# LayerNorm normalisation moved from the Vector engine to GpSimd, and the layer-0 similarity normalisation fused with its gamma and beta

A Trainium2 kernel in raw Bass, reviewed for correctness before it was run.

## The reference

~~~python
import numpy as np
import jax
import jax.numpy as jnp
def _softmax(x, axis=-1):
    return jax.nn.softmax(x, axis=axis)
def _gelu(x):
    return jax.nn.gelu(x, approximate=True)
def _silu(x):
    return jax.nn.silu(x)
def _sigmoid(x):
    return jax.nn.sigmoid(x)
def _layernorm(x, axis=-1, eps=1e-05):
    m = jnp.mean(x, axis=axis, keepdims=True)
    v = jnp.var(x, axis=axis, keepdims=True)
    return (x - m) / jnp.sqrt(v + eps)
def _scatter_add(tgt, idx, src, axis=0):
    return tgt.at[idx].add(src)
def _segment_sum(src, seg, n):
    return jax.ops.segment_sum(src, seg, n)
kernel_name = 'mk_xattn_ffn_d2_seqx_r8_cf616a'
def setup_inputs(seed: int=0):
    np.random.seed(seed)
    _w = jnp.asarray
    def _rec_inputs():
        import jax
        import jax.numpy as jnp
        _rk = jax.random.key(seed)
        x = -7.109e-05 + 0.9999 * jax.random.normal(jax.random.fold_in(_rk, 1), (4, 256, 256), jnp.float32)
        _lenS = 256 - jax.random.randint(jax.random.fold_in(_rk, 7), (4,), 0, max(1, 256 // 4) + 1, jnp.int32)
        _lenS2 = 256 - jax.random.randint(jax.random.fold_in(_rk, 8), (4,), 0, max(1, 256 // 4) + 1, jnp.int32)
        _ctx_512P = jax.random.normal(jax.random.fold_in(_rk, 11), (4, 16, 64), jnp.float32)
        _ctx_512c = jax.random.dirichlet(jax.random.fold_in(_rk, 511), 0.3 * jnp.ones((16,), jnp.float32), (4, 256))
        _ctx_512t = jnp.einsum('bsk,bkd->bsd', _ctx_512c, _ctx_512P)
        _ctx_512t = _ctx_512t * jax.lax.rsqrt(jnp.mean(jnp.square(_ctx_512t)) + 1e-12) * 0.953939
        ctx_512 = 2.81802e-05 + 1.00001 * (_ctx_512t + 0.3 * jax.random.normal(jax.random.fold_in(_rk, 611), (4, 256, 64), jnp.float32))
        return (x, ctx_512)
    x, ctx_512 = _rec_inputs()
    def _L0_xattn_setup():
        import jax, jax.numpy as jnp
        import numpy as np
        EPS = 1e-06
        IMAGE_DIMS = 256
        key = jax.random.key(seed)
        k1, k2, k3 = jax.random.split(key, 3)
        B, I, J, D = (16, 256, 256, 64)
        p = jax.random.normal(k1, (B, I, J), dtype=jnp.float32)
        k_v = jax.random.normal(k2, (B, J, D), dtype=jnp.float32)
        W_k = jax.random.normal(k3, (D, D), dtype=jnp.float32) * (1.0 / np.sqrt(D))
        b_k = jnp.zeros((D,), dtype=jnp.float32)
        ln_gamma = jnp.ones((J,), dtype=jnp.float32)
        ln_beta = jnp.zeros((J,), dtype=jnp.float32)
        return {'p': p, 'k_v': k_v, 'W_k': W_k, 'b_k': b_k, 'ln_gamma': ln_gamma, 'ln_beta': ln_beta}
    _L0_xattn_all = _L0_xattn_setup()
    _L0_xattn_in = {k: v for k, v in _L0_xattn_all.items() if k in ('W_k', 'b_k', 'ln_gamma', 'ln_beta')}
    del _L0_xattn_all
    def _L0_ffn_setup():
        import jax, jax.numpy as jnp
        import numpy as np
        def _sparsify_2to4(h):
            B, S, I = h.shape
            g = h.reshape(B, S, I // 4, 4)
            a = jnp.abs(g)
            _, idx = jax.lax.top_k(a, 2)
            pos = jnp.arange(4)
            mask = (pos == idx[..., 0:1]) | (pos == idx[..., 1:2])
            return (g * mask.astype(g.dtype)).reshape(B, S, I)
        key = jax.random.key(seed)
        k1, k2, k3, k4 = jax.random.split(key, 4)
        B, S, H, I = (4, 256, 256, 1024)
        x = jax.random.normal(k1, (B, S, H), dtype=jnp.float32)
        w_gate = jax.random.normal(k2, (H, I), dtype=jnp.float32) / np.sqrt(H)
        w_up = jax.random.normal(k3, (H, I), dtype=jnp.float32) / np.sqrt(H)
        w_down = jax.random.normal(k4, (I, H), dtype=jnp.float32) / np.sqrt(I)
        return {'x': x, 'w_gate': w_gate, 'w_up': w_up, 'w_down': w_down}
    _L0_ffn_all = _L0_ffn_setup()
    _L0_ffn_in = {k: v for k, v in _L0_ffn_all.items() if k in ('w_gate', 'w_up', 'w_down')}
    del _L0_ffn_all
    def _L1_xattn_setup():
        import jax, jax.numpy as jnp
        import numpy as np
        B, S, L = (2, 128, 128)
        DIM_Q, H, K, D_C, D_CQ, R = (256, 16, 128, 64, 192, 64)
        def _rope_tables(seq_len, dim, dtype):
            inv_freq = 1.0 / 10000.0 ** (jnp.arange(0, dim, 2, dtype=dtype) / dim)
            t = jnp.arange(seq_len, dtype=dtype)
            freqs = t[:, None] * inv_freq[None, :]
            sin = jnp.repeat(jnp.sin(freqs), 2, axis=-1)
            cos = jnp.repeat(jnp.cos(freqs), 2, axis=-1)
            return (sin, cos)
        def _rotate_half(x):
            h = x.shape[-1] // 2
            return jnp.concatenate([-x[..., h:], x[..., :h]], axis=-1)
        key = jax.random.key(seed)
        ks = jax.random.split(key, 8)
        s_in = 1.0 / np.sqrt(DIM_Q)
        s_k = 1.0 / np.sqrt(K)
        s_cq = 1.0 / np.sqrt(D_CQ)
        s_c = 1.0 / np.sqrt(D_C)
        return {'hidden_q': jax.random.normal(ks[0], (B, S, DIM_Q), jnp.float32), 'kv_c': jax.random.normal(ks[1], (B, L, D_C), jnp.float32), 'Wq': jax.random.normal(ks[2], (H * K, DIM_Q), jnp.float32) * s_in, 'w_kc_q': jax.random.normal(ks[3], (H, K, D_CQ), jnp.float32) * s_k, 'w_kc_kv': jax.random.normal(ks[4], (H, K, D_C), jnp.float32) * s_k, 'W_qr': jax.random.normal(ks[5], (H, D_CQ, R), jnp.float32) * s_cq / np.sqrt(R), 'W_kr': jax.random.normal(ks[6], (H, D_C, R), jnp.float32) * s_c, 'Wo': jax.random.normal(ks[7], (DIM_Q, H * K), jnp.float32) * s_k}
    _L1_xattn_all = _L1_xattn_setup()
    _L1_xattn_in = {k: v for k, v in _L1_xattn_all.items() if k in ('Wq', 'w_kc_q', 'w_kc_kv', 'W_qr', 'W_kr', 'Wo')}
    del _L1_xattn_all
    def _L1_ffn_setup():
        import jax, jax.numpy as jnp
        import numpy as np
        TOP_K = 8
        NUM_GROUPS = 8
        key = jax.random.key(seed)
        ks = jax.random.split(key, 6)
        T_B, T_S, H, I, E, G = (1, 256, 256, 96, 32, NUM_GROUPS)
        hidden_states = jax.random.normal(ks[0], (T_B, T_S, H), dtype=jnp.float32)
        gate_weight = jax.random.normal(ks[1], (E, H), dtype=jnp.float32) * 0.02
        gate_up_proj = jax.random.normal(ks[2], (E, 2 * I, H), dtype=jnp.float32) * 0.02
        down_proj = jax.random.normal(ks[3], (E, H, I), dtype=jnp.float32) * 0.02
        merge_groups = jax.random.randint(ks[4], (E,), 0, G, dtype=jnp.int64)
        merge_groups = merge_groups.at[:G].set(jnp.arange(G, dtype=jnp.int64))
        dominant_experts = jax.random.randint(ks[5], (G,), 0, E, dtype=jnp.int64)
        return {'hidden_states': hidden_states, 'gate_weight': gate_weight, 'gate_up_proj': gate_up_proj, 'down_proj': down_proj, 'merge_groups': merge_groups, 'dominant_experts': dominant_experts}
    _L1_ffn_all = _L1_ffn_setup()
    _L1_ffn_in = {k: v for k, v in _L1_ffn_all.items() if k in ('gate_weight', 'gate_up_proj', 'down_proj', 'merge_groups', 'dominant_experts')}
    del _L1_ffn_all
    return {'x': x, 'ctx_512': ctx_512, 'L0_xattn_W_k': _L0_xattn_in['W_k'], 'L0_xattn_b_k': _L0_xattn_in['b_k'], 'L0_xattn_ln_gamma': _L0_xattn_in['ln_gamma'], 'L0_xattn_ln_beta': _L0_xattn_in['ln_beta'], 'L0_ffn_w_gate': _L0_ffn_in['w_gate'], 'L0_ffn_w_up': _L0_ffn_in['w_up'], 'L0_ffn_w_down': _L0_ffn_in['w_down'], 'L1_xattn_Wq': _L1_xattn_in['Wq'], 'L1_xattn_w_kc_q': _L1_xattn_in['w_kc_q'], 'L1_xattn_w_kc_kv': _L1_xattn_in['w_kc_kv'], 'L1_xattn_W_qr': _L1_xattn_in['W_qr'], 'L1_xattn_W_kr': _L1_xattn_in['W_kr'], 'L1_xattn_Wo': _L1_xattn_in['Wo'], 'L1_ffn_gate_weight': _L1_ffn_in['gate_weight'], 'L1_ffn_gate_up_proj': _L1_ffn_in['gate_up_proj'], 'L1_ffn_down_proj': _L1_ffn_in['down_proj'], 'L1_ffn_merge_groups': _L1_ffn_in['merge_groups'], 'L1_ffn_dominant_experts': _L1_ffn_in['dominant_experts']}
def reference(x, ctx_512, L0_xattn_W_k, L0_xattn_b_k, L0_xattn_ln_gamma, L0_xattn_ln_beta, L0_ffn_w_gate, L0_ffn_w_up, L0_ffn_w_down, L1_xattn_Wq, L1_xattn_w_kc_q, L1_xattn_w_kc_kv, L1_xattn_W_qr, L1_xattn_W_kr, L1_xattn_Wo, L1_ffn_gate_weight, L1_ffn_gate_up_proj, L1_ffn_down_proj, L1_ffn_merge_groups, L1_ffn_dominant_experts):
    import jax
    import jax.numpy as jnp
    def _L0_xattn_ref(p, k_v, W_k, b_k, ln_gamma, ln_beta):
        import jax, jax.numpy as jnp
        import numpy as np
        EPS = 1e-06
        IMAGE_DIMS = 256
        kv = k_v @ W_k.T + b_k
        out = jnp.einsum('bij,bjd->bid', p, kv)
        scale = IMAGE_DIMS ** (-0.5)
        sim = jnp.einsum('bid,bjd->bij', out, kv) * scale
        mu = jnp.mean(sim, axis=-1, keepdims=True)
        var = jnp.var(sim, axis=-1, keepdims=True)
        sim = (sim - mu) * jax.lax.rsqrt(var + EPS) * ln_gamma + ln_beta
        attn = jax.nn.softmax(sim, axis=-1)
        return attn
    def _L0_ffn_ref(x, w_gate, w_up, w_down):
        import jax, jax.numpy as jnp
        import numpy as np
        def _sparsify_2to4(h):
            B, S, I = h.shape
            g = h.reshape(B, S, I // 4, 4)
            a = jnp.abs(g)
            _, idx = jax.lax.top_k(a, 2)
            pos = jnp.arange(4)
            mask = (pos == idx[..., 0:1]) | (pos == idx[..., 1:2])
            return (g * mask.astype(g.dtype)).reshape(B, S, I)
        h = jax.nn.silu(jnp.einsum('bsh,hi->bsi', x, w_gate)) * jnp.einsum('bsh,hi->bsi', x, w_up)
        h_sparse = _sparsify_2to4(h)
        return jnp.einsum('bsi,ih->bsh', h_sparse, w_down)
    def _L1_xattn_ref(hidden_q, kv_c, Wq, w_kc_q, w_kc_kv, W_qr, W_kr, Wo):
        import jax, jax.numpy as jnp
        import numpy as np
        B, S, L = (2, 128, 128)
        DIM_Q, H, K, D_C, D_CQ, R = (256, 16, 128, 64, 192, 64)
        def _rope_tables(seq_len, dim, dtype):
            inv_freq = 1.0 / 10000.0 ** (jnp.arange(0, dim, 2, dtype=dtype) / dim)
            t = jnp.arange(seq_len, dtype=dtype)
            freqs = t[:, None] * inv_freq[None, :]
            sin = jnp.repeat(jnp.sin(freqs), 2, axis=-1)
            cos = jnp.repeat(jnp.cos(freqs), 2, axis=-1)
            return (sin, cos)
        def _rotate_half(x):
            h = x.shape[-1] // 2
            return jnp.concatenate([-x[..., h:], x[..., :h]], axis=-1)
        b, s, _ = hidden_q.shape
        l = kv_c.shape[1]
        q_hk = (hidden_q @ Wq.T).reshape(b, s, H, K)
        q_big = jnp.einsum('bshk,hkq->bshq', q_hk, w_kc_q)
        sin, cos = _rope_tables(l, D_C, kv_c.dtype)
        kv_rope = kv_c * cos[None] + _rotate_half(kv_c) * sin[None]
        q_r = jnp.einsum('bshq,hqr->bhsr', q_big, W_qr)
        k_r = jnp.einsum('bld,hdr->bhlr', kv_rope, W_kr)
        scores = jnp.einsum('bhsr,bhlr->bhsl', q_r, k_r)
        attn = jax.nn.softmax(scores, axis=-1)
        ctx_c = jnp.einsum('bhsl,bld->bhsd', attn, kv_rope)
        ctx_lat = jnp.einsum('bhsd,hkd->bshk', ctx_c, w_kc_kv)
        out = ctx_lat.reshape(b, s, H * K) @ Wo.T
        return out
    def _L1_ffn_ref(hidden_states, gate_weight, gate_up_proj, down_proj, merge_groups, dominant_experts):
        import jax, jax.numpy as jnp
        import numpy as np
        TOP_K = 8
        NUM_GROUPS = 8
        B, S, H = hidden_states.shape
        G = dominant_experts.shape[0]
        x = hidden_states.reshape(-1, H)
        logits = jnp.einsum('th,eh->te', x, gate_weight)
        probs = jax.nn.softmax(logits.astype(jnp.float32), axis=-1).astype(logits.dtype)
        top_val, top_idx = jax.lax.top_k(probs, TOP_K)
        top_val = top_val / jnp.sum(top_val, axis=-1, keepdims=True)
        sel_group = merge_groups[top_idx]
        onehot = jax.nn.one_hot(sel_group, G, dtype=top_val.dtype)
        w_tg = jnp.einsum('tk,tkg->tg', top_val, onehot)
        gu = gate_up_proj[dominant_experts]
        dn = down_proj[dominant_experts]
        h = jnp.einsum('th,goh->tgo', x, gu)
        gate, up = jnp.split(h, 2, axis=-1)
        act = jax.nn.silu(gate) * up
        y = jnp.einsum('tgi,ghi->tgh', act, dn)
        out = jnp.einsum('tg,tgh->th', w_tg, y)
        return out.reshape(B, S, H)
    x = x + _L0_xattn_ref(_layernorm(x, axis=-1), ctx_512, L0_xattn_W_k, L0_xattn_b_k, L0_xattn_ln_gamma, L0_xattn_ln_beta)
    x = x + _L0_ffn_ref(_layernorm(x, axis=-1), L0_ffn_w_gate, L0_ffn_w_up, L0_ffn_w_down)
    x = x + _L1_xattn_ref(_layernorm(x, axis=-1), ctx_512, L1_xattn_Wq, L1_xattn_w_kc_q, L1_xattn_w_kc_kv, L1_xattn_W_qr, L1_xattn_W_kr, L1_xattn_Wo)
    x = x + _L1_ffn_ref(_layernorm(x, axis=-1), L1_ffn_gate_weight, L1_ffn_gate_up_proj, L1_ffn_down_proj, L1_ffn_merge_groups, L1_ffn_dominant_experts)
    return x
_drawn_inputs = setup_inputs
def setup_inputs(seed=0):
    import zlib
    import numpy as np
    out = dict(_drawn_inputs(seed))
    spreads = {'L0_xattn_b_k': (0.0, 0.8),
     'L0_xattn_ln_gamma': (1.0, 0.6),
     'L0_xattn_ln_beta': (0.0, 0.8)}
    factors = {'L0_xattn_W_k': 8.0,
     'L1_ffn_gate_weight': 8.0,
     'L1_ffn_gate_up_proj': 8.0,
     'L1_ffn_down_proj': 8.0}
    for name, (base, spread) in spreads.items():
        noise = np.random.default_rng([zlib.crc32(name.encode()), seed]).standard_normal(out[name].shape)
        drawn = base * np.exp(spread * noise) if base else spread * noise
        out[name] = jnp.asarray(drawn.astype(out[name].dtype))
    for name, factor in factors.items():
        out[name] = (out[name] * factor).astype(out[name].dtype)
    return out
~~~

## The kernel before

This version passed the check below.

Parts that the change does not touch are left out, as marked.

~~~python
from contextlib import ExitStack
import numpy as np
import concourse.bass as bass
from concourse import mybir
P = 128
NB = 4
S = 256
TT = 2
D = 256
DC = 64
FFN = 1024
NH = 16
HK = 128
DQ = 192
NP = NH // 2
NE = 32
NG = 8
EI = 96
GC = NG * EI
WM = NE + 2 * GC
UNITS = NB * 8
STEPS = UNITS + 6
LN_STEPS = {9: 11, 17: 12, 25: 13}
OUT_STEPS = {11: [(0, 0)], 13: [(0, 1)], 19: [(1, 0)], 21: [(1, 1)], 27: [(2, 0)], 29: [(2, 1)],
             35: [(3, 0), (3, 1)]}
LN_EPS = 1e-5
W_ORDER = (0, 2, 1, 3)
SIM_EPS = 1e-6 * D
ALU = mybir.AluOpType
ACT = mybir.ActivationFunctionType
AX = mybir.AxisListType
# ... lines 32 to 35 left out
def two_layers(nc, ins, out):
    with ExitStack() as ctx:
        def sb(name, shape, dt=F32, stack=ctx):
            return stack.enter_context(nc.sbuf_tensor(name, shape, dt))
        def sem(name):
            return ctx.enter_context(nc.semaphore(name))
# ... lines 42 to 58 left out
        X = sb("X", [P, NB * TT, D])
        XN = sb("XN", [P, TT, D])
        XH = sb("XH", [P, 2, 2, S], F32R)
        XL = sb("XL", [P, 2, 2, S], F32R)
        WH = sb("WH", [P, 2 * 2 * FFN], F32R)
        WL = sb("WL", [P, 2 * 2 * FFN], F32R)
        MH = sb("MH", [P, 2, NH * DC], F32R)
        ML = sb("ML", [P, 2, NH * DC], F32R)
        NN = sb("NN", [P, NP, D])
        KRH = sb("KRH", [P, NB * S], F32R)
        KRL = sb("KRL", [P, NB * S], F32R)
        KVN = sb("KVN", [P, NB * TT, DC])
        ident = sb("ident", [P, P])
        st6 = sb("st6", [P, TT, 6])
        st6s = sb("st6s", [P, TT, 6])
        mv = sb("mv", [P, 2, TT, 2])
        mvs = sb("mvs", [P, 2, TT, 2])
        var_eps = sb("var_eps", [P, TT])
        rstd = sb("rstd", [P, 2, TT])
        rstds = sb("rstds", [P, 2, TT])
        half = sb("half", [P, TT])
        negmax = sb("negmax", [P, 4, 4])
        rowsum = sb("rowsum", [P, 4, 4])
# ... lines 82 to 98 left out
                      ("hb3", [P, 4, S], F32), ("ab", [P, 4, S], F32), ("g1", [P, 2, S], BF16),
                      ("g2", [P, 2, S], BF16), ("g3", [P, 2, S], BF16), ("e2", [P, 2, S], BF16),
                      ("f2", [P, 2, S], BF16), ("wins", [P, 4, S], BF16)],
                     [("stageM", [P, 2, WM], F32), ("sg0", [P, 2, 384], F32), ("sg1", [P, 2, 384], F32),
                      ("act0", [P, GC], F32), ("act1", [P, GC], F32),
                      ("actT0", [P, 6, P], F32), ("actT1", [P, 6, P], F32)])
        r5 = overlay([("krB", [P, NP, P], F32), ("kckv", [P, NH, DC], F32)],
                     [("wd", [P, 8, D], F32)],
                     [("dnT", [P, 6, D], F32)])
        r6 = overlay([("simn", [P, TT, S], F32), ("gamma", [P, S], F32), ("beta", [P, S], F32), ("outS", [P, S], F32R)],
                     [("onehot", [P, NG, NE], F32), ("pgrp", [P, NG, NE], F32),
                      ("prob", [P, 2, NE], F32), ("left", [P, NE], F32), ("psel", [P, NE], F32)])
        WkA = sb("WkA", [P, P])
        mx8 = sb("mx8", [P, 8])
        rneg = sb("rneg", [P, 1])
        top8 = sb("top8", [P, 8])
        wsum = sb("wsum", [P, NG])
        tsum = sb("tsum", [P, 1])
        trcp = sb("trcp", [P, 1])
        wtg = sb("wtg", [P, NG])
        simn, gamma, beta, outS = (r6[k] for k in ("simn", "gamma", "beta", "outS"))
        onehot, pgrp, prob, left, psel = (r6[k] for k in ("onehot", "pgrp", "prob", "left", "psel"))
        wq, kcq, qr = r1["wq"], r1["kcq"], r1["qr"]
        qS = [r1["qS0"], r1["qS1"]]
        woT, ctxT = r2["woT"], [r2["ctx0"], r2["ctx1"]]
        ctxA, KTH, KTL, KVH, KVL, lat = (r3[k] for k in ("ctxA", "KTH", "KTL", "KVH", "KVL", "lat"))
        Pb, PT = [r3["P0"], r3["P1"]], [r3["PT0"], r3["PT1"]]
        stage = r4["stage"]
        kT, kTrot, cosT, sinT, kN, kNrot, cosN, sinN = (
            r3[k] for k in ("kT", "kTrot", "cosT", "sinT", "kN", "kNrot", "cosN", "sinN"))
        Esb = r4["Esb"]
        hb = [r4[f"hb{i}"] for i in range(4)]
        ab, g1, g2, g3, e2, f2, wins = (r4[k] for k in ("ab", "g1", "g2", "g3", "e2", "f2", "wins"))
        stageM, sg, actb, actT = r4["stageM"], [r4["sg0"], r4["sg1"]], [r4["act0"], r4["act1"]], [r4["actT0"], r4["actT1"]]
        krB, kckv, wd, dnT = r5["krB"], r5["kckv"], r5["wd"], r5["dnT"]
        bank = ctx.enter_context(nc.psum_tensor("bank", [P, 8, 512], F32))
        ld_x = [sem(f"ld_x{b}") for b in range(NB)]
        ld_kv, ld_gb, ld_rope, ld_wgu, ld_wd, ld_moe, ld_dn, ld_idx, ld_id = (
            sem(f"ld_{k}") for k in ("kv", "gb", "rope", "wgu", "wd", "moe", "dn", "idx", "id"))
        ld_fold = [sem(f"ld_fold{c}") for c in range(4)]
        q0_low = sem("q0_low")
        stored = sem("stored")
        dve_step, pool_step = sem("dve_step"), sem("pool_step")
        ln_stats, ln_rstd, ln_norm, ln_T, ln_hi = (sem(k) for k in ("ln_stats", "ln_rstd", "ln_norm", "ln_T", "ln_hi"))
        ln_lo = sem("ln_lo")
        x_done = sem("x_done")
        kvT_ready, kvT_hi, kvT_lo, kv_ready, kv_hi, kv_lo = (
            sem(k) for k in ("kvT_ready", "kvT_hi", "kvT_lo", "kv_ready", "kv_hi", "kv_lo"))
        out_ready, out_hi, out_lo, sim_ready, sim_stats, sim_rstd, sim_max, sim_exp = (
            sem(k) for k in ("out_ready", "out_hi", "out_lo", "sim_ready", "sim_stats", "sim_rstd", "sim_max", "sim_exp"))
        fD, fD_out, fE, fE_out, fM, fM_hi, fM_lo, fN, fN_out = (
            sem(k) for k in ("fD", "fD_out", "fE", "fE_out", "fM", "fM_hi", "fM_lo", "fN", "fN_out"))
        w_hi, w_lo, ffn_G, ffn_U, ffn_silu, ffn_h, ffn_abs, ffn_cmp, ffn_hs, ffn_D = (
            sem(k) for k in ("w_hi", "w_lo", "ffn_G", "ffn_U", "ffn_silu", "ffn_h", "ffn_abs", "ffn_cmp", "ffn_hs", "ffn_D"))
        q_ready, q_hi, sc_ready, sc_max, p_exp, p_rcp, p_norm, pt_ready, pt_out0, pt_out1, pv_ready, ctx_out, o_ready, o_out, q_lo, rope_done = (
            sem(k) for k in ("q_ready", "q_hi", "sc_ready", "sc_max", "p_exp", "p_rcp", "p_norm", "pt_ready",
                             "pt_out0", "pt_out1", "pv_ready", "ctx_out", "o_ready", "o_out", "q_lo", "rope_done"))
        m_hi, m_lo, g_ready, u_ready, r_max, r_exp, m_silu, m_act, at_ready, at_out, dn_ready, x_out = (
            sem(k) for k in ("m_hi", "m_lo", "g_ready", "u_ready", "r_max", "r_exp", "m_silu", "m_act",
                             "at_ready", "at_out", "dn_ready", "x_out"))
        WHm = WH[:, 0:2 * WM].rearrange("p (t c) -> p t c", t=2)
        WLm = WL[:, 0:2 * WM].rearrange("p (t c) -> p t c", t=2)
        WHf = WH[:, :].rearrange("p (t s k m) -> p t s k m", t=2, s=2, k=4)
        WLf = WL[:, :].rearrange("p (t s k m) -> p t s k m", t=2, s=2, k=4)
        def f32(ap):
            return ap.bitcast(F32)
        def xin_done(eng, n):
            b = n % 4
            for stage_, s_, count in ((0, out_ready, b + 1), (1, ffn_U, 2 * b + 2), (2, q_ready, 8 * b + 8),
                                      (3, u_ready, 2 * b + 2)):
                if n // 4 == stage_:
                    eng.wait_ge(s_, count)
        def ln_bank(n):
            return 6 if n in LN_STEPS.values() else 7
        def out_bank(b, it):
            return 7 if (b, it) == (NB - 1, 1) else 6
        block = ctx.enter_context(nc.Block())
        @block.sync
        def _(sp):
            sp.dma_start(ctxA[0:65, :], ins["ctxA"]).then_inc(ld_kv, 16)
            sp.dma_start(WkA[0:65, :], ins["WkA"]).then_inc(ld_kv, 16)
            sp.dma_start(ident[:, :], ins["ident"]).then_inc(ld_id, 16)
            for b in range(NB):
                sp.dma_start(X[:, 2 * b:2 * b + 2, :], ins["x"][b].rearrange("(t p) d -> p t d", p=P)).then_inc(ld_x[b], 16)
            sp.dma_start(gamma[:, :], ins["gamma"].partition_broadcast(P)).then_inc(ld_gb, 16)
            sp.dma_start(beta[:, :], ins["beta"].partition_broadcast(P)).then_inc(ld_gb, 16)
            for c in range(4):
                hs = slice(4 * c, 4 * c + 4)
                for tile, name in ((kcq, "kcq"), (wq, "wq"), (kckv, "kckv"), (woT, "woT")):
                    sp.dma_start(tile[:, hs], ins[name][:, hs]).then_inc(ld_fold[c], 16)
                sp.dma_start(qr[0:96, :, hs], ins["qr"][:, :, hs]).then_inc(ld_fold[c], 16)
                sp.dma_start(krB[:, 2 * c:2 * c + 2], ins["krB"][:, 2 * c:2 * c + 2]).then_inc(ld_fold[c], 16)
            sp.dma_start(stage[:], ins["wgu"]).then_inc(ld_wgu, 16)
            sp.dma_start(dom[:, :], ins["dom"]).then_inc(ld_idx, 16)
            sp.dma_start(mg[:, :], ins["mg"].partition_broadcast(P)).then_inc(ld_idx, 16)
            sp.wait_ge(fM, NP)
            sp.wait_ge(fN, NP)
            sp.dma_start(wd[:], ins["wd"]).then_inc(ld_wd, 16)
            for tile, name in ((kT, "kT"), (kTrot, "kTrot"), (cosT, "cosT"), (sinT, "sinT"), (kN, "kN"),
                               (kNrot, "kNrot"), (cosN, "cosN"), (sinN, "sinN")):
                sp.dma_start(tile[:], ins[name]).then_inc(ld_rope, 16)
            sp.wait_ge(ld_idx, 32)
            expert = [sp.value_load(dom[0:1, g:g + 1], min_val=0, max_val=NE - 1) for g in range(NG)]
            sp.wait_ge(x_done, 8)
            for t in range(2):
                sp.dma_start(stageM[:, t, 0:NE], ins["gwT"][:, t, :]).then_inc(ld_moe, 16)
            for g in range(NG):
                for s in range(2):
                    at = NE + s * GC + g * EI
                    sp.dma_start(stageM[:, :, at:at + EI],
                                 ins["gup"][bass.ds(expert[g], 1), s].rearrange("a p t c -> p (a t) c")).then_inc(ld_moe, 16)
            for g in range(NG):
                done = 0
                while done < EI:
                    row = g * EI + done
                    k = min(EI - done, P - row % P)
                    sp.dma_start(dnT[row % P:row % P + k, row // P, :],
                                 ins["dn"][bass.ds(expert[g], 1), done:done + k].rearrange("a i d -> (a i) d")).then_inc(ld_dn, 16)
                    done += k
            for t in range(NB * TT):
                sp.wait_ge(x_out, t + 1)
                sp.dma_start(out[t // 2, (t % 2) * P:(t % 2 + 1) * P, :], X[:, t, :]).then_inc(stored, 16)
            sp.wait_ge(stored, 16 * NB * TT)
        N_DN = sum(len({(g * EI) // P, (g * EI + EI - 1) // P}) for g in range(NG))
        @block.gpsimd
        def _(pool):
            step = [0]
            def link(ins_):
                step[0] += 1
                ins_.then_inc(pool_step, 1)
                pool.wait_ge(pool_step, step[0])
            link(pool.memset(half[:], -0.5))
            def ln(n):
                pool.wait_ge(ln_stats, n + 1)
                link(pool.tensor_scalar(var_eps[:], mv[:, n % 2, :, 1], LN_EPS, 1.0, ALU.add, ALU.mult))
                pool.tensor_tensor(rstd[:, n % 2, :], var_eps[:], half[:], ALU.pow).then_inc(ln_rstd, 1)
                pool.wait_ge(ln_rstd, n + 1)
            def sim(b):
                pool.wait_ge(sim_stats, b + 1)
                link(pool.tensor_scalar(var_eps[:], mvs[:, b % 2, :, 1], SIM_EPS, 1.0, ALU.add, ALU.mult))
                pool.tensor_tensor(rstds[:, b % 2, :], var_eps[:], half[:], ALU.pow).then_inc(sim_rstd, 1)
                pool.wait_ge(sim_rstd, b + 1)
            ln(0)
            ln(1)
            for b in range(NB):
                ln(b + 2)
                sim(b)
            ln(6)
            pool.wait_ge(ld_rope, 16 * 8)
            kT4 = kT[:].rearrange("p (b l) -> p b l", b=NB)
            kTrot4 = kTrot[:].rearrange("p (b l) -> p b l", b=NB)
            kN4 = kN[:].rearrange("p (b t) d -> p b t d", b=NB)
            kNrot4 = kNrot[:].rearrange("p (b t) d -> p b t d", b=NB)
            for t in range(TT):
                for tab, dst in ((cosN, kN4), (sinN, kNrot4)):
                    link(pool.tensor_tensor(dst[:, :, t, :], dst[:, :, t, :],
                                            tab[:, t, :].unsqueeze(1).broadcast_to([P, NB, DC]), ALU.mult))
            link(pool.tensor_tensor(KVN[:], kN[:], kNrot[:], ALU.add))
            link(pool.tensor_tensor(kT4, kT4, cosT[:, :].unsqueeze(1).broadcast_to([P, NB, S]), ALU.mult))
            link(pool.tensor_tensor(kTrot4, kTrot4, sinT[:, :].unsqueeze(1).broadcast_to([P, NB, S]), ALU.mult))
            ln(7)
            link(pool.tensor_tensor(kT[:], kT[:], kTrot[:], ALU.add))
            link(pool.tensor_copy(KRH[:], kT[:]))
            pool.tensor_tensor(KRL[:], kT[:], f32(KRH[:]), ALU.subtract).then_inc(rope_done, 1)
            for n in range(8, 11):
                ln(n)
            def scale(u):
                pool.wait_ge(p_rcp, u + 1)
                for h in range(4):
                    last = pool.tensor_scalar(Pb[u % 2][:, h, :], Pb[u % 2][:, h, :], rowrcp[:, u % 4, h:h + 1], 1.0,
                                              ALU.mult, ALU.mult)
                last.then_inc(p_norm, 1)
            for u in range(STEPS):
                if 1 <= u <= UNITS:
                    scale(u - 1)
                if u in (7, 15, 23, 31):
                    ln(11 + u // 8)
            ln(15)
        @block.scalar
        def _(act):
            def ln_high(n):
                act.wait_ge(ln_T, n + 1)
                if n >= 2:
                    xin_done(act, n - 2)
                act.activation(XH[:, n % 2, :, :], bank[:, ln_bank(n), :].rearrange("p (t s) -> p t s", t=2),
                               ACT.Copy).then_inc(ln_hi, 1)
            for c in range(2):
                act.wait_ge(kvT_ready, c + 1)
# ... lines 287 to 307 left out
            def sim_softmax(b):
                act.wait_ge(sim_max, b + 1)
                for it in range(TT):
                    last = act.activation(simn[:, it, :], simn[:, it, :], ACT.Exp, bias=negmax[:, b % 4, it:it + 1],
                                          accum_out=rowsum[:, b % 4, it:it + 1])
                last.then_inc(sim_exp, 1)
# ... lines 314 to 386 left out
                    last.then_inc(p_exp, 1)
                if u == UNITS + 1:
                    router_and_silu(0)
                if u in (4, 5, 6, 7):
                    c = u - 4
                    if c == 0:
                        act.wait_ge(ld_moe, 16 * 18)
                    t, a = c // 2, (c % 2) * (WM // 2)
                    act.activation(WHm[:, t, a:a + WM // 2], stageM[:, t, a:a + WM // 2], ACT.Copy).then_inc(m_hi, 1)
            for t in range(8):
                if t in (2, 4):
                    ln_high(13 + t // 2)
                if t < 7:
                    router_and_silu(t + 1)
                act.wait_ge(at_ready, t + 1)
                if t >= 2:
                    act.wait_ge(dn_ready, t - 1)
                act.activation(actT[t % 2][:].rearrange("p (a c) s -> p a (c s)", a=2),
                               bank[:, 2 * (t % 2):2 * (t % 2) + 2, 0:384], ACT.Copy).then_inc(at_out, 1)
        @block.vector
        def _(dve):
            step = [0]
            def mark(ins_):
                step[0] += 1
                ins_.then_inc(dve_step, 1)
            def sync():
                dve.wait_ge(dve_step, step[0])
            def ln_start(n):
                b, stage_ = n % 4, n // 4
                if stage_ == 0:
                    dve.wait_ge(ld_x[b], 16)
                elif stage_ < 3:
                    dve.wait_ge(x_done, n - 3)
                else:
                    dve.wait_ge(o_out, 2 * b + 2)
                if n >= 1:
                    dve.wait_ge(ln_stats, n)
                for it in range(TT):
                    mark(dve.bn_stats(st6[:, it, :], X[:, 2 * b + it, :]))
                sync()
                for it in range(TT):
                    last = dve.bn_aggr(mv[:, n % 2, it, :], st6[:, it, :])
                last.then_inc(ln_stats, 1)
            def ln_finish(n):
                b = n % 4
                dve.wait_ge(ln_rstd, n + 1)
                if n >= 1:
                    dve.wait_ge(ln_T, n)
                for it in range(TT):
                    last = dve.tensor_scalar(XN[:, it, :], X[:, 2 * b + it, :], mv[:, n % 2, it, 0:1], rstd[:, n % 2, it:it + 1],
                                             ALU.subtract, ALU.mult)
                last.then_inc(ln_norm, 1)
            def ln_low(n):
                dve.wait_ge(ln_T, n + 1)
                dve.wait_ge(ln_hi, n + 1)
                dve.tensor_tensor(XL[:, n % 2, :, :], bank[:, ln_bank(n), :].rearrange("p (t s) -> p t s", t=2),
                                  f32(XH[:, n % 2, :, :]), ALU.subtract).then_inc(ln_lo, 1)
            ln_start(0)
            ln_start(1)
            for c in range(2):
                dve.wait_ge(kvT_hi, c + 1)
                dve.tensor_tensor(KTL[:, c * 512:(c + 1) * 512], bank[:, c, :], f32(KTH[:, c * 512:(c + 1) * 512]),
                                  ALU.subtract).then_inc(kvT_lo, 1)
            for c in range(2):
                dve.wait_ge(kv_hi, c + 1)
                dve.tensor_tensor(KVL[:, 4 * c:4 * c + 4, :], bank[:, 2 + c, :].rearrange("p (g d) -> p g d", g=4),
                                  f32(KVH[:, 4 * c:4 * c + 4, :]), ALU.subtract).then_inc(kv_lo, 1)
            ln_finish(0)
            ln_finish(1)
            ln_low(0)
            ln_low(1)
            def fold_step(i):
                if i >= 1:
                    dve.wait_ge(fM_hi, i)
                    dve.tensor_tensor(ML[:, :, (i - 1) * P:i * P], bank[:, 3, 0:2 * P].rearrange("p (t d) -> p t d", t=2),
                                      f32(MH[:, :, (i - 1) * P:i * P]), ALU.subtract).then_inc(fM_lo, 1)
                if i < NP:
                    dve.wait_ge(fE, i + 1)
                    if i >= 1:
                        dve.wait_ge(fM, i)
                    dve.tensor_copy(Esb[:, :], bank[:, 2, 0:D]).then_inc(fE_out, 1)
            def sim_update(b):
                dve.wait_ge(sim_exp, b + 1)
                mark(dve.reciprocal(rowrcp[:, b % 4, 0:TT], rowsum[:, b % 4, 0:TT]))
                sync()
                for it in range(TT):
                    last = dve.scalar_tensor_tensor(X[:, 2 * b + it, :], simn[:, it, :], rowrcp[:, b % 4, it:it + 1],
                                                    X[:, 2 * b + it, :], ALU.mult, ALU.add)
                last.then_inc(x_done, 1)
            def w_low(i):
                dve.wait_ge(w_hi, i + 1)
                c = slice(W_ORDER[i] * FFN, (W_ORDER[i] + 1) * FFN)
                dve.tensor_tensor(WL[:, c], stage[:, c], f32(WH[:, c]), ALU.subtract).then_inc(w_lo, 1)
            for b in range(NB):
                dve.wait_ge(out_hi, b + 1)
                dve.tensor_tensor(outS[64:128, :], bank[64:128, 4, 0:S], f32(outS[64:128, :]), ALU.subtract).then_inc(out_lo, 1)
                ln_start(b + 2)
                if b >= 1:
                    sim_update(b - 1)
                fold_step(2 * b)
                ln_finish(b + 2)
                ln_low(b + 2)
                dve.wait_ge(sim_ready, b + 1)
                if b >= 1:
                    dve.wait_ge(sim_stats, b)
                simb = bank[:, 5, :].rearrange("p (t s) -> p t s", t=2)
                for it in range(TT):
                    mark(dve.bn_stats(st6s[:, it, :], simb[:, it, :]))
                sync()
                for it in range(TT):
                    last = dve.bn_aggr(mvs[:, b % 2, it, :], st6s[:, it, :])
                last.then_inc(sim_stats, 1)
                if b == 2:
                    w_low(0)
                    w_low(1)
                if b == 3:
                    w_low(2)
                dve.wait_ge(sim_rstd, b + 1)
                for it in range(TT):
                    mark(dve.tensor_scalar(simn[:, it, :], simb[:, it, :], mvs[:, b % 2, it, 0:1], rstds[:, b % 2, it:it + 1],
                                           ALU.subtract, ALU.mult))
                if b == 0:
                    dve.wait_ge(ld_gb, 32)
                sync()
                mark(dve.tensor_tensor(simn[:], simn[:], gamma[:, :].unsqueeze(1).broadcast_to([P, TT, S]), ALU.mult))
                sync()
                mark(dve.tensor_tensor(simn[:], simn[:], beta[:, :].unsqueeze(1).broadcast_to([P, TT, S]), ALU.add))
                sync()
                dve.tensor_reduce(negmax[:, b % 4, 0:TT], simn[:], AX.X, ALU.max, negate=True).then_inc(sim_max, 1)
                fold_step(2 * b + 1)
            w_low(3)
            sim_update(NB - 1)
            fold_step(NP)
            ln_start(6)
            ln_finish(6)
            def add_x(b):
                dve.wait_ge(ffn_D, b + 1)
                dve.tensor_tensor(X[:, 2 * b:2 * b + 2, :], bank[:, 6, :].rearrange("p (t d) -> p t d", t=2),
                                  X[:, 2 * b:2 * b + 2, :], ALU.add).then_inc(x_done, 1)
            def between(b):
                ln_low(6 + b)
                if b >= 1:
                    add_x(b - 1)
                ln_start(7 + b)
                ln_finish(7 + b)
            for u in range(8):
                h = hb[u % 4]
                dve.wait_ge(ffn_silu, u + 1)
                dve.wait_ge(ffn_U, u + 1)
                dve.tensor_tensor(h[:], bank[:, 4:6, :].rearrange("p a (k s) -> p (a k) s", k=2), h[:], ALU.mult).then_inc(ffn_h, 1)
                if u % 2 == 0 and u >= 2:
                    between(u // 2 - 1)
                dve.wait_ge(ffn_abs, u + 1)
                pairs = ab[:].rearrange("p (a c) s -> p a c s", c=2)
                mark(dve.tensor_tensor(g1[:], pairs[:, :, 0, :], pairs[:, :, 1, :], ALU.is_ge))
                mark(dve.tensor_tensor(g2[:], ab[:, 0:2, :], ab[:, 2:4, :], ALU.is_ge))
                mark(dve.tensor_tensor(g3[:, 0, :], ab[:, 0, :], ab[:, 3, :], ALU.is_ge))
                dve.tensor_tensor(g3[:, 1, :], ab[:, 1, :], ab[:, 2, :], ALU.is_ge).then_inc(ffn_cmp, 1)
                dve.wait_ge(ffn_cmp, u + 1)
                sync()
                mark(dve.tensor_tensor(e2[:], g2[:], g3[:], ALU.add))
                mark(dve.tensor_tensor(f2[:, 0, :], g2[:, 0, :], g3[:, 1, :], ALU.add))
                mark(dve.tensor_tensor(f2[:, 1, :], g2[:, 1, :], g3[:, 0, :], ALU.add))
                sync()
                mark(dve.tensor_tensor(wins[:, 0, :], e2[:, 0, :], g1[:, 0, :], ALU.add))
                mark(dve.tensor_tensor(wins[:, 1, :], e2[:, 1, :], g1[:, 0, :], ALU.subtract))
                mark(dve.tensor_tensor(wins[:, 2, :], g1[:, 1, :], f2[:, 0, :], ALU.subtract))
                mark(dve.tensor_tensor(wins[:, 3, :], f2[:, 1, :], g1[:, 1, :], ALU.add))
                sync()
                for k, (at, op) in enumerate(((1.5, ALU.is_ge), (0.5, ALU.is_ge), (-0.5, ALU.is_ge), (1.5, ALU.is_le))):
                    last = dve.scalar_tensor_tensor(h[:, k, :], wins[:, k, :], at, h[:, k, :], op, ALU.mult)
                last.then_inc(ffn_hs, 1)
            between(3)
            def q_low(b, pr):
                q = qS[b % 2]
                at = 7 if b else pr % 4
                dve.wait_ge(q_hi, 8 * b + pr + 1)
                dve.tensor_tensor(q[64:128, 2 * pr, :], bank[0:64, at, 0:S], f32(q[0:64, 2 * pr, :]), ALU.subtract)
                dve.tensor_tensor(q[0:64, 2 * pr + 1, :], bank[64:128, at, 0:S], f32(q[64:128, 2 * pr + 1, :]),
                                  ALU.subtract).then_inc(q_lo if b else q0_low, 1)
            def router(t):
                logits = bank[:, 2 * (t % 2), 0:NE]
                dve.wait_ge(g_ready, t + 1)
                mark(dve.max(mx8[:, :], logits))
                sync()
                dve.tensor_scalar(rneg[:, :], mx8[:, 0:1], -1.0, None, ALU.mult).then_inc(r_max, 1)
                dve.wait_ge(r_exp, t + 1)
                pr_ = prob[:, t % 2, :]
                mark(dve.max(top8[:, :], pr_))
                sync()
                mark(dve.match_replace(left[:, :], top8[:, :], pr_, -1.0))
                mark(dve.tensor_reduce(tsum[:, :], top8[:, :], AX.X, ALU.add))
                sync()
                mark(dve.scalar_tensor_tensor(psel[:, :], left[:, :], 0.0, pr_, ALU.is_lt, ALU.mult))
                mark(dve.reciprocal(trcp[:, :], tsum[:, :]))
                sync()
                mark(dve.tensor_tensor(pgrp[:], onehot[:], psel[:, :].unsqueeze(1).broadcast_to([P, NG, NE]), ALU.mult))
                sync()
                mark(dve.tensor_reduce(wsum[:, :], pgrp[:], AX.X, ALU.add))
                sync()
                mark(dve.tensor_scalar(wtg[:, :], wsum[:, :], trcp[:, 0:1], None, ALU.mult))
                sync()
            def add_o(b, it):
                dve.wait_ge(o_ready, 2 * b + it + 1)
                dve.tensor_tensor(X[:, 2 * b + it, :], bank[:, out_bank(b, it), 0:D], X[:, 2 * b + it, :], ALU.add).then_inc(o_out, 1)
            for pr in range(4):
                q_low(0, pr)
            add_x(3)
            for pr in range(4, NP):
                q_low(0, pr)
            ln_low(10)
            for g in range(NG):
                mark(dve.tensor_scalar(onehot[:, g, :], mg[:, :], float(g), None, ALU.is_equal))
            for u in range(STEPS):
                if 2 <= u <= UNITS + 1:
                    v = u - 2
                    dve.wait_ge(pt_ready, 2 * v + 1)
                    if v // 2 >= 2:
                        dve.wait_ge(pv_ready, v // 2 - 1)
                    dve.tensor_copy(PT[v // 2 % 2][:, 0, :, (v % 2) * P:(v % 2 + 1) * P],
                                    bank[:, 4, :].rearrange("p (h s) -> p h s", h=4)).then_inc(pt_out0, 1)
                if 1 <= u <= UNITS:
                    v = u - 1
                    dve.wait_ge(p_exp, v + 1)
                    dve.reciprocal(rowrcp[:, v % 4, :], rowsum[:, v % 4, :]).then_inc(p_rcp, 1)
                if u < UNITS:
                    dve.wait_ge(sc_ready, u + 1)
                    dve.tensor_reduce(negmax[:, u % 4, :],
                                      bank[:, 2 * (u % 2):2 * (u % 2) + 2, :].rearrange("p a (h s) -> p (a h) s", h=2),
                                      AX.X, ALU.max, negate=True).then_inc(sc_max, 1)
                if u in (8, 16, 24, 32):
                    ln_finish(10 + u // 8)
                if u - 1 in OUT_STEPS and u < UNITS:
                    add_o(*OUT_STEPS[u - 1][0])
                if u < 24:
                    q_low(u // 8 + 1, u % 8)
                if u in LN_STEPS:
                    ln_low(LN_STEPS[u])
                if u >= 4 and u % 2 == 0 and u <= UNITS + 2:
                    w = (u - 4) // 2
                    b, quad = w // 4, w % 4
                    dve.wait_ge(pv_ready, w + 1)
                    if b >= 2:
                        dve.wait_ge(o_ready, 2 * (b - 1))
                    dve.tensor_copy(ctxT[b % 2][:, 2 * quad:2 * quad + 2, :],
                                    bank[:, 6, :].rearrange("p (c s) -> p c s", c=2)).then_inc(ctx_out, 1)
                if u == UNITS + 1:
                    router(0)
                if u in (7, 15, 23, 31):
                    ln_start(11 + u // 8)
                if u in (5, 6, 7, 8):
                    c = u - 5
                    t, a = c // 2, (c % 2) * (WM // 2)
                    dve.wait_ge(m_hi, c + 1)
                    dve.tensor_tensor(WLm[:, t, a:a + WM // 2], stageM[:, t, a:a + WM // 2],
                                      f32(WHm[:, t, a:a + WM // 2]), ALU.subtract).then_inc(m_lo, 1)
            def weighted(t):
                dve.wait_ge(u_ready, t + 1)
                dve.wait_ge(m_silu, t + 1)
                if t >= 2:
                    dve.wait_ge(at_ready, t - 1)
                for g in range(NG):
                    last = dve.scalar_tensor_tensor(actb[t % 2][:, g * EI:(g + 1) * EI],
                                                    bank[:, 4 + g // 4, (g % 4) * EI:(g % 4 + 1) * EI], wtg[:, g:g + 1],
                                                    sg[t % 2][:, g // 4, (g % 4) * EI:(g % 4 + 1) * EI], ALU.mult, ALU.mult)
                last.then_inc(m_act, 1)
            weighted(0)
            add_o(3, 0)
            add_o(3, 1)
            def finish(t):
                dve.wait_ge(dn_ready, t + 1)
                dve.tensor_tensor(X[:, t, :], bank[:, 6, 0:D], X[:, t, :], ALU.add).then_inc(x_out, 1)
            ln_start(15)
            for t in range(8):
                if t:
                    weighted(t)
                if t in (2, 4):
                    ln_low(13 + t // 2)
                if t == 3:
                    ln_finish(15)
                if t < 7:
                    router(t + 1)
                if t >= 1:
                    finish(t - 1)
            finish(7)
        @block.tensor
        def _(pe):
            def three(dst, pairs):
                n = 0
                for sh, sl, mh, ml in pairs:
                    for a, m in ((sh, mh), (sl, mh), (sh, ml)):
                        last = pe.matmul(dst, a, m, start=(n == 0), stop=(n == 3 * len(pairs) - 1))
                        n += 1
                return last
            def ln_transpose(n):
                pe.wait_ge(ln_norm, n + 1)
                if n in LN_STEPS.values():
                    pe.wait_ge(ctx_out, 4 * (n - 10) - 1)
                elif n == 14:
                    pe.wait_ge(o_out, 2 * NB)
                elif n >= 1:
                    pe.wait_ge(ln_lo, n)
                for it in range(TT):
                    for t in range(2):
                        last = pe.transpose(bank[:, ln_bank(n), t * S + it * P:t * S + (it + 1) * P], XN[:, it, t * P:(t + 1) * P], ident[:, :])
                last.then_inc(ln_T, 1)
            pe.wait_ge(ld_kv, 32)
            for c in range(2):
                pe.matmul(bank[:, c, :], WkA[0:65, :], ctxA[0:65, c * 512:(c + 1) * 512], start=True, stop=True).then_inc(kvT_ready, 1)
            for g in range(NB * TT):
                last = pe.matmul(bank[:, 2 + g // 4, (g % 4) * P:(g % 4 + 1) * P], ctxA[0:65, g * P:(g + 1) * P], WkA[0:65, :],
                                 start=True, stop=True)
                if g % 4 == 3:
                    last.then_inc(kv_ready, 1)
            pe.wait_ge(ld_id, 16)
            ln_transpose(0)
            ln_transpose(1)
            def fold(i):
                if i < NP:
                    if i % 2 == 0:
                        pe.wait_ge(ld_fold[i // 2], 96)
                    for c in range(2):
                        h = 2 * i + c
# ... lines 710 to 949 left out
def layout(i):
# ... lines 951 to 969 left out
    out = {
        "x": x, "ctxA": ctxA, "WkA": np.concatenate([WkA, WkA], axis=1), "ident": np.eye(P, dtype=np.float32),
        "gamma": i["L0_xattn_ln_gamma"], "beta": i["L0_xattn_ln_beta"],
        "wq": i["L1_xattn_Wq"].reshape(NH, HK, D).transpose(1, 0, 2),
        "kcq": i["L1_xattn_w_kc_q"].transpose(1, 0, 2),
# ... lines 975 to 987 left out
def kernel(**inputs):
# ... lines 989 to 992 left out
    ins = {k: nc.dram_tensor(f"in_{k}", v.shape, mybir.dt.from_np(v.dtype), kind="ExternalInput").ap()
           for k, v in arrays.items()}
    out = nc.dram_tensor("out_x", (NB, S, D), F32, kind="ExternalOutput").ap()
# ... lines 996 to 999 left out
~~~

## The change

The change takes load off the Vector engine. After GpSimd computes a LayerNorm's `rstd`, it now writes the normalised `XN` itself and signals `ln_norm`, so the `ln_rstd` round trip and `ln_finish` disappear. In the layer-0 similarity path, four steps become two fused `scalar_tensor_tensor` steps: `(sim - mean) * gamma` straight from PSUM while GpSimd computes `rstds`, then `* rstds + beta`. `fold_step(2 * b + 1)` moves between the two steps to fill the wait for `sim_rstd`.

~~~diff
--- before.py
+++ after.py
@@ -138,9 +138,9 @@
         ld_fold = [sem(f"ld_fold{c}") for c in range(4)]
         q0_low = sem("q0_low")
         stored = sem("stored")
         dve_step, pool_step = sem("dve_step"), sem("pool_step")
-        ln_stats, ln_rstd, ln_norm, ln_T, ln_hi = (sem(k) for k in ("ln_stats", "ln_rstd", "ln_norm", "ln_T", "ln_hi"))
+        ln_stats, ln_norm, ln_T, ln_hi = (sem(k) for k in ("ln_stats", "ln_norm", "ln_T", "ln_hi"))
         ln_lo = sem("ln_lo")
         x_done = sem("x_done")
         kvT_ready, kvT_hi, kvT_lo, kv_ready, kv_hi, kv_lo = (
             sem(k) for k in ("kvT_ready", "kvT_hi", "kvT_lo", "kv_ready", "kv_hi", "kv_lo"))
@@ -228,12 +228,18 @@
                 ins_.then_inc(pool_step, 1)
                 pool.wait_ge(pool_step, step[0])
             link(pool.memset(half[:], -0.5))
             def ln(n):
+                b = n % 4
                 pool.wait_ge(ln_stats, n + 1)
                 link(pool.tensor_scalar(var_eps[:], mv[:, n % 2, :, 1], LN_EPS, 1.0, ALU.add, ALU.mult))
-                pool.tensor_tensor(rstd[:, n % 2, :], var_eps[:], half[:], ALU.pow).then_inc(ln_rstd, 1)
-                pool.wait_ge(ln_rstd, n + 1)
+                link(pool.tensor_tensor(rstd[:, n % 2, :], var_eps[:], half[:], ALU.pow))
+                if n >= 1:
+                    pool.wait_ge(ln_T, n)
+                for it in range(TT):
+                    last = pool.tensor_scalar(XN[:, it, :], X[:, 2 * b + it, :], mv[:, n % 2, it, 0:1], rstd[:, n % 2, it:it + 1],
+                                              ALU.subtract, ALU.mult)
+                last.then_inc(ln_norm, 1)
             def sim(b):
                 pool.wait_ge(sim_stats, b + 1)
                 link(pool.tensor_scalar(var_eps[:], mvs[:, b % 2, :, 1], SIM_EPS, 1.0, ALU.add, ALU.mult))
                 pool.tensor_tensor(rstds[:, b % 2, :], var_eps[:], half[:], ALU.pow).then_inc(sim_rstd, 1)
@@ -426,17 +432,8 @@
                 sync()
                 for it in range(TT):
                     last = dve.bn_aggr(mv[:, n % 2, it, :], st6[:, it, :])
                 last.then_inc(ln_stats, 1)
-            def ln_finish(n):
-                b = n % 4
-                dve.wait_ge(ln_rstd, n + 1)
-                if n >= 1:
-                    dve.wait_ge(ln_T, n)
-                for it in range(TT):
-                    last = dve.tensor_scalar(XN[:, it, :], X[:, 2 * b + it, :], mv[:, n % 2, it, 0:1], rstd[:, n % 2, it:it + 1],
-                                             ALU.subtract, ALU.mult)
-                last.then_inc(ln_norm, 1)
             def ln_low(n):
                 dve.wait_ge(ln_T, n + 1)
                 dve.wait_ge(ln_hi, n + 1)
                 dve.tensor_tensor(XL[:, n % 2, :, :], bank[:, ln_bank(n), :].rearrange("p (t s) -> p t s", t=2),
@@ -450,10 +447,8 @@
             for c in range(2):
                 dve.wait_ge(kv_hi, c + 1)
                 dve.tensor_tensor(KVL[:, 4 * c:4 * c + 4, :], bank[:, 2 + c, :].rearrange("p (g d) -> p g d", g=4),
                                   f32(KVH[:, 4 * c:4 * c + 4, :]), ALU.subtract).then_inc(kv_lo, 1)
-            ln_finish(0)
-            ln_finish(1)
             ln_low(0)
             ln_low(1)
             def fold_step(i):
                 if i >= 1:
@@ -483,9 +478,8 @@
                 ln_start(b + 2)
                 if b >= 1:
                     sim_update(b - 1)
                 fold_step(2 * b)
-                ln_finish(b + 2)
                 ln_low(b + 2)
                 dve.wait_ge(sim_ready, b + 1)
                 if b >= 1:
                     dve.wait_ge(sim_stats, b)
@@ -495,31 +489,30 @@
                 sync()
                 for it in range(TT):
                     last = dve.bn_aggr(mvs[:, b % 2, it, :], st6s[:, it, :])
                 last.then_inc(sim_stats, 1)
+                if b == 0:
+                    dve.wait_ge(ld_gb, 32)
+                dve.wait_ge(sim_stats, b + 1)
+                for it in range(TT):
+                    mark(dve.scalar_tensor_tensor(simn[:, it, :], simb[:, it, :], mvs[:, b % 2, it, 0:1], gamma[:, :],
+                                                  ALU.subtract, ALU.mult))
+                fold_step(2 * b + 1)
                 if b == 2:
                     w_low(0)
                     w_low(1)
                 if b == 3:
                     w_low(2)
                 dve.wait_ge(sim_rstd, b + 1)
                 for it in range(TT):
-                    mark(dve.tensor_scalar(simn[:, it, :], simb[:, it, :], mvs[:, b % 2, it, 0:1], rstds[:, b % 2, it:it + 1],
-                                           ALU.subtract, ALU.mult))
-                if b == 0:
-                    dve.wait_ge(ld_gb, 32)
-                sync()
-                mark(dve.tensor_tensor(simn[:], simn[:], gamma[:, :].unsqueeze(1).broadcast_to([P, TT, S]), ALU.mult))
-                sync()
-                mark(dve.tensor_tensor(simn[:], simn[:], beta[:, :].unsqueeze(1).broadcast_to([P, TT, S]), ALU.add))
+                    mark(dve.scalar_tensor_tensor(simn[:, it, :], simn[:, it, :], rstds[:, b % 2, it:it + 1], beta[:, :],
+                                                  ALU.mult, ALU.add))
                 sync()
                 dve.tensor_reduce(negmax[:, b % 4, 0:TT], simn[:], AX.X, ALU.max, negate=True).then_inc(sim_max, 1)
-                fold_step(2 * b + 1)
             w_low(3)
             sim_update(NB - 1)
             fold_step(NP)
             ln_start(6)
-            ln_finish(6)
             def add_x(b):
                 dve.wait_ge(ffn_D, b + 1)
                 dve.tensor_tensor(X[:, 2 * b:2 * b + 2, :], bank[:, 6, :].rearrange("p (t d) -> p t d", t=2),
                                   X[:, 2 * b:2 * b + 2, :], ALU.add).then_inc(x_done, 1)
@@ -527,9 +520,8 @@
                 ln_low(6 + b)
                 if b >= 1:
                     add_x(b - 1)
                 ln_start(7 + b)
-                ln_finish(7 + b)
             for u in range(8):
                 h = hb[u % 4]
                 dve.wait_ge(ffn_silu, u + 1)
                 dve.wait_ge(ffn_U, u + 1)
@@ -613,10 +605,8 @@
                     dve.wait_ge(sc_ready, u + 1)
                     dve.tensor_reduce(negmax[:, u % 4, :],
                                       bank[:, 2 * (u % 2):2 * (u % 2) + 2, :].rearrange("p a (h s) -> p (a h) s", h=2),
                                       AX.X, ALU.max, negate=True).then_inc(sc_max, 1)
-                if u in (8, 16, 24, 32):
-                    ln_finish(10 + u // 8)
                 if u - 1 in OUT_STEPS and u < UNITS:
                     add_o(*OUT_STEPS[u - 1][0])
                 if u < 24:
                     q_low(u // 8 + 1, u % 8)
@@ -661,10 +651,8 @@
                 if t:
                     weighted(t)
                 if t in (2, 4):
                     ln_low(13 + t // 2)
-                if t == 3:
-                    ln_finish(15)
                 if t < 7:
                     router(t + 1)
                 if t >= 1:
                     finish(t - 1)
~~~

## The check

The check is the build for the chip, then a run in the instruction-level simulator with its race detector on. The run must end, and the outputs must be finite and agree with the reference within bounds. The ways it can end:

A. it passes
B. a data race: two accesses to the same memory (SBUF, PSUM or DRAM) that nothing orders, a PSUM bank conflict among them
C. a semaphore race: a wait that different increments can meet, or an increment or clear that is not ordered with a wait and can change what the wait sees
D. deadlock or hang: instructions wait on each other for ever, whether the build finds the cycle, the simulator stops, or the run times out
E. NaN or inf turns up in an output or on the way
F. wrong values: finite, but they differ from the reference by more than the check allows
G. a read of memory that was never written or still holds another tile's data, or an access out of bounds
H. the build refuses the kernel: no space, an operand or instruction that the hardware rules do not allow, or a check of the builder such as low-precision accumulation
I. the chip stops the program with an error

## The review, before the run

**LayerNorm on GpSimd**

- `XN` has one buffer. GpSimd overwrites it only after `pool.wait_ge(ln_T, n)`, when the transposes of n-1 are done, and PE reads it after `ln_norm >= n + 1`. Safe.
- `rstd` and `var_eps` are written through `link`, so they are complete before use. The write of `rstd[:, n % 2]` follows the `ln_T >= n - 1` wait in `ln(n-1)`, which implies the XN reads of n-2 ended.
- `mv[:, n % 2]` now has a later GpSimd reader. DVE rewrites it in `ln_start(n)`, and every such call follows `ln_low(n-2)`, which waits `ln_T >= n - 1`. Checked: 2 after 0, 3 after 1, 6 after 4, 7 after 5, 8 after 6, 11 (u=7) after 9, 12 after 10, 13 (u=23) after 11 (u=9), 14 (u=31) after 12 (u=17), 15 after 13 (u=25). Safe.
- `X` is read after `ln_stats`, which DVE raises after its own wait on the load, `x_done` or `o_out`. DVE's next write of the same rows needs a matmul that consumed this LayerNorm. Safe.
- `ln_norm` gets 16 increments from GpSimd alone, on the second of two in-order instructions. `scale` already uses that convention.
- GpSimd's new `ln_T` waits concern the previous LayerNorm. `ln(11)` to `ln(14)` follow `ln_start` at u=7, 15, 23, 31, and no DVE wait before those calls needs a later GpSimd step. No cycle.
- All operands are in SBUF, with two fp32 `[P, 1]` scalars. Legal on GpSimd.

**Similarity path**

- The first fused step has one PSUM tensor (`simb`), gamma from SBUF and `mvs` as scalar. `dve.wait_ge(sim_stats, b + 1)` covers `mvs`, and the `ld_gb` wait now precedes gamma and beta.
- Bank 5 is read earlier than before, so a release that was late enough stays late enough.
- Numerics: `(s - mu) * gamma * rstd + beta` differs from the old order by rounding only.
- `simn` from batch b-1 is consumed by `sim_update(b - 1)` before it is overwritten.

**Least trusted place: `simn` between the two fused steps**

The first step is `mark(dve.scalar_tensor_tensor(simn[:, it, :], simb[:, it, :], ..., gamma[:, :], ...))`. The second reads it in place: `dve.scalar_tensor_tensor(simn[:, it, :], simn[:, it, :], rstds..., beta[:, :], ...)`. The old code had `sync()` after the subtract step and again after the gamma multiply. Now only the reduction has one. The first step signals `dve_step`, and nothing waits for it before the second.

The waits in between, for b=0:

- `fold_step(1)` waits `fM_hi >= 1`, `fE >= 2` and `fM >= 1`. The visible chain behind the M result is `fE_out` from `fold_step(0)`, ahead of the fused step. `fE` should come from PE's own chain; PE's part is not shown.
- `sim_rstd >= 1` comes from GpSimd's `sim(0)`, which waits only `sim_stats >= 1`, raised by `bn_aggr`, also ahead of the fused step.
- At b=2 and b=3 the `w_hi` waits should follow ACT's weight copies.

So no visible wait implies that the first step's writes landed. The ML subtract and the `Esb` copy sit between as ordinary DVE instructions, and neither's completion is waited on. The Trainium skill's VectorE page says DVE's drain does not make a same-engine read-after-write safe. It also reports that one intervening DVE op removed the stale read on silicon, so values may be right. A detector that requires semaphore ordering would still report it. Every other such dependency on DVE in the visible code is closed by `sync()`, `x_done`, `o_out`, `ffn_cmp` or similar.

**Second doubt: moved `fold_step(2 * b + 1)`**

It now precedes `sim_max`, yet needs ACT's `fM_hi` count 2b+1. If ACT runs `sim_softmax(b)` before that copy, DVE and ACT wait on each other. ACT's loop is not shown, so this stays open. The order that copies first is natural, because its inputs are ready early.

**Chances:** A 20%, B 61%, C 1%, D 13%, E 1%, F 2%, G 1%, H 1%, I 0%.

Forecast: B

## The result

The version failed with a data race.

~~~text
RaceCondition: Single-core race (core 0)
READ(simn) without proper synchronization with prior op WRITE(simn) which is DVE instruction #26, but this READ is only synchronized with DVE instructions through #25.
Prior Instruction I-1348 : DVE TensorScalarPtr wait:S[sim_stats]>=1 out=[dt.float32@simn_set:[[512, 128], [1, 256]]] in=[dt.float32@bank_set+2560:[[4096, 128], [1, 256]], dt.float32@mvs_set:[[8, 128], [1, 1]], dt.float32@gamma_set:[[256, 128], [1, 256]]] op0=AluOpType.subtract reverse0=False op1=AluOpType.mult reverse1=False apply_transpose=False is_tensor_scalar_addr=False is_scalar_tensor_tensor=True is_tensor_tensor_scan=False negate_second_output=False  update:S[dve_step]++1
Current Instruction I-1356 : DVE TensorScalarPtr wait:S[sim_rstd]>=1 out=[dt.float32@simn_set:[[512, 128], [1, 256]]] in=[dt.float32@simn_set:[[512, 128], [1, 256]], dt.float32@rstds_set:[[4, 128], [1, 1]], dt.float32@beta_set:[[256, 128], [1, 256]]] op0=AluOpType.mult reverse0=False op1=AluOpType.add reverse1=False apply_transpose=False is_tensor_scalar_addr=False is_scalar_tensor_tensor=True is_tensor_tensor_scan=False negate_second_output=False  update:S[dve_step]++1
~~~

## The repair

A later version passed the same check. Against the failing version:

~~~diff
--- before.py
+++ after.py
@@ -497,18 +497,19 @@
                     mark(dve.scalar_tensor_tensor(simn[:, it, :], simb[:, it, :], mvs[:, b % 2, it, 0:1], gamma[:, :],
                                                   ALU.subtract, ALU.mult))
                 fold_step(2 * b + 1)
                 if b == 2:
                     w_low(0)
                     w_low(1)
                 if b == 3:
                     w_low(2)
                 dve.wait_ge(sim_rstd, b + 1)
+                sync()
                 for it in range(TT):
                     mark(dve.scalar_tensor_tensor(simn[:, it, :], simn[:, it, :], rstds[:, b % 2, it:it + 1], beta[:, :],
                                                   ALU.mult, ALU.add))
                 sync()
                 dve.tensor_reduce(negmax[:, b % 4, 0:TT], simn[:], AX.X, ALU.max, negate=True).then_inc(sim_max, 1)
             w_low(3)
             sim_update(NB - 1)
             fold_step(NP)
             ln_start(6)
~~~

## Why

**The fault.** The new code writes `simn` and then reads it in place on the same engine, with no wait on the write:

`mark(dve.scalar_tensor_tensor(simn[:, it, :], simb[:, it, :], mvs[:, b % 2, it, 0:1], gamma[:, :],`

`mark(dve.scalar_tensor_tensor(simn[:, it, :], simn[:, it, :], rstds[:, b % 2, it:it + 1], beta[:, :],`

The first raises `dve_step` through `mark`. Nothing waits for that value before the second is issued. The old code had `sync()` after the subtract, after the gamma multiply and after the beta add. The rewrite kept only the last one, before the reduction.

**Counting to the message.** The Vector block is printed in full, so its instructions can be numbered from 1:

- `ln_start(0)` and `ln_start(1)`: four each, #1 to #8.
- Two `KTL` subtracts and two `KVL` subtracts: #9 to #12.
- `ln_low(0)` and `ln_low(1)`: #13 and #14.
- Trip b=0: the `outS` subtract #15, `ln_start(2)` #16 to #19, the `Esb` copy of `fold_step(0)` #20, `ln_low(2)` #21.
- `bn_stats` #22 and #23, `bn_aggr` #24 and #25.
- The first fused step: #26 for it=0 and #27 for it=1.

So #26 is the first write of `simn` in trip b=0. #25 is the `bn_aggr` that raises `sim_stats`. This agrees with the tool: the prior instruction carries `wait:S[sim_stats]>=1` and reads `gamma_set`. The current one carries `wait:S[sim_rstd]>=1` and reads `beta_set`.

**Why the order stops at #25.** The reader waits for `sim_rstd`. GpSimd raises that after `pool.wait_ge(sim_stats, b + 1)`, and DVE raises `sim_stats` at #25. The chain therefore proves completion through #25 and no further. `fold_step(1)` lies between and adds #28 and #29 and waits on `fM_hi`, `fE` and `fM`. Those did not bring #26 into the proven set, as the message shows.

**The repair.** One line does it: `sync()` after `dve.wait_ge(sim_rstd, b + 1)`. Marks up to that point in trip b=0 are two for each of three `ln_start` calls, two for the `bn_stats` on `simb`, and two for the first fused step: ten. `sync()` waits for `dve_step >= 10`. Exactly ten increments have been issued, so both writes must be complete. In later trips `step[0]` is again the number of marks issued so far, so the same holds. This supplies the missing order for the read of `simn` and for its overwrite. It is a cure, since the reader now waits for the completion of the write it uses.

**What has nothing to do with it.** The move of the LayerNorm normalisation to GpSimd, the removal of `ln_rstd`, and the new place of `fold_step(2 * b + 1)` all remain in the version that passes. So does the fused arithmetic.

**Not settled.** The tool reports one pair only: it=0 of trip b=0. By the code, it=1 has the same gap. The later trips look the same, though parts of PE and ACT are left out. Whether the values would have come out right without the wait was not run.

## On a chip

Probably little harm here, but nothing guarantees it. The Trainium skill's page "VectorE: DVE Perf Modes" says the drain does not make a same-engine read-after-write safe, and that in its measured cases one intervening DVE op removed the stale read; here #27, #28 and #29 stand between #26 and its reader. This exact sequence was not run on a chip.

## The review in hindsight

The forecast was right, and for the right pair of instructions. The deciding step was to list the waits between the two fused steps and follow each as far as the printed code allows: "raised by `bn_aggr`, also ahead of the fused step". That is the tool's "only synchronized with DVE instructions through #25" in other words. Noting that `mark` signals `dve_step` "and nothing waits for it before the second" completed the argument. The review also kept apart the likely values on silicon and what a detector that requires semaphore ordering demands.

The deadlock doubt over the moved `fold_step(2 * b + 1)` was left open because ACT's loop is not shown. The later version keeps the move and passes, which closes it. The same run bears out the safe verdicts on `XN`, `mv`, `X` and the `ln_norm` counts.

## What to carry to other kernels

When separate steps on one engine are fused or reordered, list each remaining pair where one instruction reads what an earlier one wrote, and find the wait that covers that write. Of the waiting engine's own earlier work, a wait on another engine's semaphore covers what that engine had waited for, directly or through others, before it signalled: here `sim_rstd` reached back to `bn_aggr` and not to the step issued after it. Other instructions in between may hide the latency, but the checker did not count them as order here.
